# A change to a kernel

A Trainium2 kernel in raw Bass. Each change is traced through the code before it is run; then its result is given, and at the end why.

## The inputs

From the reference program:

~~~python
kernel_name = 'mk_gnn_preln_d2_gnn_r32_3b72fb'
~~~

The reference program's inputs, by name, type and shape:

~~~text
x: float32 [3125, 32]
src: int32 [103125]
dst: int32 [103125]
edge_attr_4: float32 [103125, 4]
edge_attr_8: float32 [103125, 8]
L0_gnn_W1: float32 [8, 64]
L0_gnn_b1: float32 [64]
L0_gnn_W2: float32 [64, 64]
L0_gnn_b2: float32 [64]
L0_gnn_W3: float32 [64, 256]
L0_gnn_b3: float32 [256]
L0_gnn_Ws: float32 [8, 8]
L0_gnn_Wv: float32 [8, 8]
~~~

## The kernel

This version passes the check below. Parts that the changes do not touch are left out, as marked.

~~~python
from contextlib import ExitStack
import concourse.bass as bass
from concourse import mybir
F32 = mybir.dt.float32
BF16 = mybir.dt.bfloat16
FP16 = mybir.dt.float16
I32 = mybir.dt.int32
ALU = mybir.AluOpType
ACT = mybir.ActivationFunctionType
X = mybir.AxisListType.X
P = 128
N, F, E = 3125, 32, 103125
MUL, HR, NB = 8, 64, 8
NTP = 4 * MUL * MUL
TG = 8
TH = TG // 2
GROUPS = 102
TILES = GROUPS * TG
BLOCKS = -(-N // P)
LAST = N - (BLOCKS - 1) * P
WT = 8
WG = 64
US = MUL + 1
VEC = 3 * US * MUL
MV = VEC + MUL
KEYS = BLOCKS * WT
COLS = BLOCKS * P
ACOLS = 3136
# ... lines 29 to 35 stand in the diff
C_VEC = C_MSG / 3.0 ** 0.5
C_SELF = MUL ** -0.5
def build(nc, x, src, dst, first, sh, rad, w1, w2, w3, bias12, b3, wself, perm, ident, spread, out):
    h_table = nc.dram_tensor("h_table", (COLS, F), F32, kind="Internal").ap()
    msg_table = nc.dram_tensor("msg_table", (GROUPS, P, TG * F), F32, kind="Internal").ap()
    ctx = ExitStack()
    with ctx:
        def sb(name, shape, dt):
            return ctx.enter_context(nc.sbuf_tensor(name, shape, dt))
        def sem(name):
            return ctx.enter_context(nc.semaphore(name))
        ps = ctx.enter_context(nc.psum_tensor("ps", [P, 8, 512], F32))
# ... lines 48 to 50 left out
        agg_ps = ps[0:WG, 7, 0:MV]
        turn_ps = ps[0:F, 7, 256:256 + WG]
        counts = sb("counts", [P, BLOCKS, ACOLS], FP16)
        packed = sb("packed", [P, COLS], F32)
        agg_t = packed[0:F, :]
        rad_sb = packed[32:32 + 2 * NB, 0:2048].rearrange("p (s n) -> p s n", s=4)
        w1_sb = packed[32:32 + 2 * NB, 2048:2048 + P]
# ... lines 58 to 63 stand in the diff
        w3_sb = sb("w3_sb", [P, NTP], F32)
        b12_sb = sb("b12_sb", [P, 2], F32)
        b3_rows = sb("b3_rows", [P, NTP], BF16)
        ones_bf = sb("ones_bf", [P, P], BF16)
        wself_sb = sb("wself_sb", [F, F], F32)
        perm_sb = sb("perm_sb", [F, F], F32)
        iota_a = sb("iota_a", [P, P], FP16)
# ... lines 71 to 79 left out
        hot = sb("hot", [P, TH * P + TH * KEYS + TG * WG], F32)
# ... lines 81 to 83 left out
        work = sb("work", [P, TH * 192 + TG * MV], F32)
        prod_s = work[:, 0:TH * 192].rearrange("p (t n) -> p t n", t=TH)
        terms = work[:, TH * 192:].rearrange("p (t n) -> p t n", t=TG)
        vec_terms = terms[:, :, 0:VEC].rearrange("p t (i n) -> p t i n", i=3)
        t01 = sb("t01", [P, TH, MUL], F32)
        agg_sb = sb("agg_sb", [WG, F], F32)
        ident_w = sb("ident_w", [WG, WG], F32)
        stage = sb("stage", [P, 2, 2, KEYS], FP16)
# ... lines 92 to 97 stand in the diff
        scratch_f = carve(early, 4 * TILES, TILES)
        x_in, h_in, xc_in, sq_in = (nodes(carve(early, 5 * TILES + k * NF, NF)) for k in range(4))
        free = counts[:, 0:EARLY, :].rearrange("p a b -> p (a b)").bitcast(F32)
        iota_all = free[:, 0:ACOLS]
        oh_all = free[:, ACOLS:3 * ACOLS].rearrange("p (s n) -> p s n", s=2)
        rows = free[:, 3 * ACOLS:3 * ACOLS + 4 * TG * (F + 1)].rearrange("p (s t f) -> p s t f", s=4, t=TG)
# ... lines 104 to 117 stand in the diff
        s_iota = sem("s_iota")
        s_b3 = sem("s_b3")
        s_b3rows = sem("s_b3rows")
        s_htab = sem("s_htab")
        s_ht = sem("s_ht")
        s_htc = sem("s_htc")
        s_self = sem("s_self")
        s_selfc = sem("s_selfc")
        s_rad = [sem(f"s_rad{k}") for k in range(4)]
        s_sh = [sem(f"s_sh{k}") for k in range(4)]
        s_gather = [sem(f"s_gather{k}") for k in range(4)]
        s_idx = [sem(f"s_idx{k}") for k in range(4)]
        s_dot = sem("s_dot")
        s_prep = sem("s_prep")
        s_l1, s_y1, s_l2, s_y2 = sem("s_l1"), sem("s_y1"), sem("s_l2"), sem("s_y2")
        s_tpw, s_prod, s_sum, s_msg, s_whole = sem("s_tpw"), sem("s_prod"), sem("s_sum"), sem("s_msg"), sem("s_whole")
        s_cur, s_dist, s_lane, s_key, s_place = sem("s_cur"), sem("s_dist"), sem("s_lane"), sem("s_key"), sem("s_place")
        s_addc = sem("s_addc")
# ... lines 136 to 142 stand in the diff
        s_ready, s_all, s_scat, s_scats, s_sumst, s_spread = (sem("s_ready"), sem("s_all"), sem("s_scat"), sem("s_scats"),
                                                              sem("s_sumst"), sem("s_spread"))
        s_rows = [sem(f"s_rows{k}") for k in range(4)]
        s_grows = [sem(f"s_grows{k}") for k in range(4)]
        s_layer0, s_cleared, s_alliota = sem("s_layer0"), sem("s_cleared"), sem("s_alliota")
# ... lines 148 to 155 stand in the diff
                for k in range(1, 5):
                    step(4 * i + k, k % 4, i + 1 + k // 4, False, False)
            step(GROUPS - 1, 1, (GROUPS - 2) // 4 + 1, False, True)
        def dense(eng):
            eng.wait_ge(s_dense, 1)
            return nc.values_load(dense_sb[0:1, 0:1], engines=[eng.engine], min_val=0, max_val=1,
                                  skip_runtime_bounds_check_because="a comparison's result")
        def general(eng):
            return 1 - dense(eng)
# ... lines 165 to 173 left out
        def _(sp):
            full = BLOCKS - 1
            sp.wait_ge(s_init, 1)
            sp.dma_start(x_in[:, 0:full, :], x[0:full * P, :].rearrange("(b p) f -> p b f", p=P)).then_inc(s_x, 16)
            sp.dma_start(x_in[0:LAST, full, :], x[full * P:N, :]).then_inc(s_x, 16)
            sp.dma_start(ident_sb, ident).then_inc(s_in, 16)
            sp.dma_start(ident_w[:, :], ident[0:WG, 0:WG]).then_inc(s_in, 16)
            for to, fr in ((w1_sb, w1), (w2_sb[:, :], w2), (w3_sb[:, :], w3), (b12_sb[:, :], bias12),
                           (wself_sb[:, :], wself), (perm_sb[:, :], perm)):
                sp.dma_start(to, fr).then_inc(s_in, 16)
# ... lines 184 to 193 left out
            sp.dma_start(h_table.rearrange("(b p) f -> p b f", p=P), h_in).then_inc(s_htab, 16)
# ... lines 195 to 210 left out
            loads(GROUPS - 5, 1, 1, False, True)
            with sp.If(general(sp)):
                sp.wait_ge(s_stored, 16 * GROUPS)
                sp.wait_ge(s_ready, 1)
                def fetch(g, slot, use, first_step, last):
                    if not first_step:
# ... lines 217 to 244 stand in the diff
                pool.sem_inc(s_go, 1)
                for t in range(TG):
                    nc.gpsimd.indirect_dma_start(
                        h_src[:, slot % 2, t, :], None, h_table,
                        bass.IndirectOffsetOnAxis(ap=idx_sb[:, slot, t:t + 1], axis=0)).then_inc(s_gather[slot], 16)
            def prepare(g, slot, use, first_step, last):
                if not last:
# ... lines 252 to 254 left out
                pool.wait_ge(s_gather[slot], 16 * TG * use)
                pool.wait_ge(s_sh[slot], 16 * use)
# ... lines 257 to 263 left out
                nc.gpsimd.tensor_tensor(both, hv, sh1.unsqueeze(3).to_broadcast((P, TG, 3, MUL)), ALU.mult).then_inc(s_dot, 1)
# ... lines 265 to 267 left out
                nc.gpsimd.tensor_tensor(lhs_s[:, slot % 2, :, 8:16], both[:, :, 0, :], both[:, :, 1, :], ALU.add).then_inc(s_dot, 1)
                pool.wait_ge(s_dot, 3 * g + 2)
                nc.gpsimd.tensor_tensor(lhs_s[:, slot % 2, :, 8:16], lhs_s[:, slot % 2, :, 8:16], both[:, :, 2, :], ALU.add).then_inc(s_dot, 1)
                pool.wait_ge(s_dot, 3 * g + 3)
                nc.gpsimd.tensor_tensor(both, hv, sh0.unsqueeze(3).to_broadcast((P, TG, 3, MUL)), ALU.mult).then_inc(s_prep, 1)
# ... lines 273 to 278 stand in the diff
                    if not first_step:
                        pool.wait_ge(s_scats, TILES + TG * g - 3 * TG)
                    nc.gpsimd.tensor_copy(idx_sb[:, slot, :], src_all[:, bass.ds(g * TG, TG)]).then_inc(s_fetch, 1)
                    pool.wait_ge(s_fetch, g + 1)
                    pool.sem_inc(s_go, 1)
# ... lines 284 to 288 left out
        @block.tensor
        def _(pe):
            pe.wait_ge(s_in, 16 * 10)
# ... lines 292 to 305 stand in the diff
            def layer1(g, slot, use):
                pe.wait_ge(s_rad[slot], 16 * use)
                pe.wait_ge(s_y2, g)
                nc.tensor.matmul(mlp_ps, w1_sb, rad_sb[:, slot, :], start=True, stop=True).then_inc(s_l1, 1)
            def layer2(g, slot):
                pe.wait_ge(s_y1, g + 1)
                nc.tensor.matmul(mlp_ps, w2_sb[:, :], y2[:, slot % 2, :], start=True, stop=True).then_inc(s_l2, 1)
            def weights(g, slot, half, first_step):
                pe.wait_ge(s_y2, g + 1)
                if not first_step:
                    pe.wait_ge(s_prod, 2 * g + half - 1)
                q = slice(64 * half, 64 * half + 64)
                for two in range(2):
                    nc.tensor.matmul(tpw_ps[:, half, two * 512:two * 512 + 512], ones_bf[q, :],
                                     b3_rows[q, :].unsqueeze(1).to_broadcast((64, 2, NTP)), start=True, stop=False)
                    for t in (2 * two, 2 * two + 1):
                        m = nc.tensor.matmul(tpw_ps[:, half, t * NTP:(t + 1) * NTP], y2[q, slot % 2, t * P:(t + 1) * P],
                                             w3_sb[q, :], start=False, stop=(t == 2 * two + 1))
                m.then_inc(s_tpw, 1)
            def count_pairs(g, half, first_step):
                pairs = (2 * half, 2 * half + 1)
                pe.wait_ge(s_lane, 2 * g + half + 1)
                pe.wait_ge(s_key, 2 * g + half + 1)
                for pair in pairs:
                    if not (first_step and pair < 2):
                        pe.wait_ge(s_stage, 4 * g + pair - 1)
                    for t in (2 * pair, 2 * pair + 1):
                        m = nc.tensor.matmul(cnt_ps[:, pair % 2, (t % 2) * KEYS:(t % 2 + 1) * KEYS],
                                             oh_a[:, half, t % TH, :], oh_k[:, half, t % TH, :], start=True, stop=True)
                    m.then_inc(s_cnt, 1)
            def aggregate(g, half):
                pe.wait_ge(s_msg, 2 * g + half + 1)
                pe.wait_ge(s_place, 2 * g + half + 1)
                if half == 0:
                    pe.wait_ge(s_aggadd, g + 1)
                for t in range(half * TH, half * TH + TH):
                    m = nc.tensor.matmul(agg_ps, oh_w[:, t, :], terms[:, t, :], start=(t == 0), stop=(t == TG - 1))
# ... lines 343 to 348 stand in the diff
                if not last:
                    layer1(g + 1, (slot + 1) % 4, use + (slot == 3))
                weights(g, slot, 1, first_step)
                if not last:
                    layer2(g + 1, (slot + 1) % 4)
            def scatter(landed, done):
                def sum_rows(g, slot, use, first_step, last):
                    pe.wait_ge(landed[slot], use * (16 if landed is s_rows else 16 * TG))
                    for t in range(TG):
                        pe.wait_ge(s_all, done + TG * g + t + 1)
                        for b in range(BANKS):
                            m = nc.tensor.matmul(ps[0:F + 1, b, 0:BANK], rows[:, slot, t, :], oh_all[:, t % 2, b * BANK:(b + 1) * BANK],
                                                 start=(first_step and t == 0), stop=(last and t == TG - 1))
                        m.then_inc(s_scats, 1)
                every_group(pe, sum_rows)
                pe.wait_ge(s_scats, done + TILES)
                pe.sem_inc(s_scat, 1)
# ... lines 366 to 386 stand in the diff
                every_group(pe, only_weights)
                pe.wait_ge(s_prod, 2 * GROUPS)
                scatter(s_rows, 0)
            pe.wait_ge(s_layer0, 1)
            for b in range(BLOCKS):
                m = nc.tensor.matmul(ps[:, b // 16, (b % 16) * F:(b % 16 + 1) * F], agg_t[:, b * P:(b + 1) * P], perm_sb[:, :],
# ... lines 393 to 432 stand in the diff
                    act.wait_ge(s_tpw, 2 * g - 2)
                nc.scalar.activation(y2[:, slot % 2, :], mlp_ps, ACT.Silu, bias=b12_sb[:, 0:1]).then_inc(s_y1, 1)
# ... lines 435 to 437 left out
            def lanes(g, slot, half, first_step):
                act.wait_ge(s_cur, g + 1)
                if not first_step:
                    act.wait_ge(s_cnt, 4 * g + 2 * half - 2)
                for k in range(TH):
                    m = nc.scalar.activation(oh_a[:, half, k, :], iota_a[:, :], ACT.Abs, scale=-1.0,
                                             bias=cur[:, slot % 2, 0, half * TH + k:half * TH + k + 1])
                m.then_inc(s_dist, 1)
                act.wait_ge(s_dist, 2 * g + half + 1)
                nc.scalar.activation(oh_a[:, half, :, :], oh_a[:, half, :, :], ACT.Relu, scale=-1.0, bias=1.0).then_inc(s_lane, 1)
            def unload(g, half, first_step):
                for pair in (2 * half, 2 * half + 1):
                    act.wait_ge(s_cnt, 4 * g + pair + 1)
                    if not (first_step and pair < 2):
# ... lines 452 to 464 stand in the diff
            def only_silu(g, slot, use, first_step, last):
                if not last:
                    silu1(g + 1, (slot + 1) % 4, first_step)
                    silu2(g + 1, (slot + 1) % 4)
                act.wait_ge(s_whole, g + 1)
# ... lines 470 to 480 stand in the diff
            def link(ins):
# ... lines 482 to 509 stand in the diff
            nc.vector.tensor_scalar(w3_sb[:, 128:NTP], w3_sb[:, 128:NTP], C_MSG, None, ALU.mult)
            nc.vector.tensor_scalar(wself_sb[:, :], wself_sb[:, :], C_SELF, None, ALU.mult)
            nc.vector.tensor_scalar(b3_f[:, 1, 0:64], b3_f[:, 0, 0:64], C_MSG, None, ALU.mult)
            nc.vector.tensor_scalar(b3_f[:, 1, 64:128], b3_f[:, 0, 64:128], C_VEC, None, ALU.mult)
            link(nc.vector.tensor_scalar(b3_f[:, 1, 128:NTP], b3_f[:, 0, 128:NTP], C_MSG, None, ALU.mult))
# ... lines 515 to 519 left out
            nc.vector.tensor_tensor(b3_parts[:, 2, :], b3_f[:, 0, :], b3_parts[:, 1, :], ALU.subtract).then_inc(s_b3, 1)
# ... lines 521 to 532 left out
            nc.vector.tensor_reduce(chk[:, 3:4], tables[:, 2:3, :], X, ALU.min)
            link(nc.vector.tensor_tensor(scratch_f[:, 0:TILES - SPAN + 1], first_bc[:, SPAN - 1:TILES],
                                         first_bc[:, 0:TILES - SPAN + 1], ALU.subtract))
            link(nc.vector.tensor_reduce(chk[:, 4:5], scratch_f[:, 0:TILES - SPAN + 1], X, ALU.min))
            for k, (op, bound) in enumerate(((ALU.is_le, WT - 1), (ALU.is_ge, 0), (ALU.is_le, WG - 1), (ALU.is_ge, 0), (ALU.is_ge, 1))):
                nc.vector.tensor_scalar(chk[:, k:k + 1], chk[:, k:k + 1], float(bound), None, op)
            link(nc.vector.memset(chk[:, 6:7], 1.0))
# ... lines 540 to 550 stand in the diff
                dve.wait_ge(s_cur, g + 1)
                if not first_step:
                    dve.wait_ge(s_cnt, 4 * g + 2 * half - 2)
                for k in range(TH):
                    t = half * TH + k
                    m = nc.vector.tensor_scalar(oh_k[:, half, k, :], iota_k[:, :], cur[:, slot % 2, 1, t:t + 1], None, ALU.is_equal)
                m.then_inc(s_key, 1)
            def places(g, slot, half, first_step):
                if not first_step:
                    dve.wait_ge(s_agg, 2 * g + half - 1)
                ts = slice(half * TH, half * TH + TH)
                nc.vector.tensor_tensor(oh_w[:, ts, :], iota_w[:, :].unsqueeze(1).to_broadcast((P, TH, WG)),
                                        cur[:, slot % 2, 2, ts].unsqueeze(2).to_broadcast((P, TH, WG)), ALU.is_equal).then_inc(s_place, 1)
            def products(g, slot, half, first_step, between):
                ts = slice(half * TH, half * TH + TH)
                w = tpw_ps[:, half, :].rearrange("p (t n) -> p t n", n=NTP)
                if half == 0:
                    dve.wait_ge(s_prep, g + 1)
                dve.wait_ge(s_tpw, 2 * g + half + 1)
                if not (first_step and half == 0):
                    dve.wait_ge(s_sum, 2 * g + half)
                nc.vector.tensor_tensor(prod_s.rearrange("p t (u w) -> p t u w", w=MUL),
                                        w[:, :, 0:192].rearrange("p t (u w) -> p t u w", w=MUL),
                                        lhs_s[:, slot % 2, ts, :].unsqueeze(3).to_broadcast((P, TH, 24, MUL)), ALU.mult)
                between(0)
                for i in range(3):
                    m = nc.vector.tensor_tensor(vec_terms[:, ts, i, 0:64].rearrange("p t (u w) -> p t u w", w=MUL),
                                                w[:, :, 192:256].rearrange("p t (u w) -> p t u w", w=MUL),
                                                lhs_v[:, slot % 2, ts, i, :].unsqueeze(3).to_broadcast((P, TH, MUL, MUL)), ALU.mult)
                    if i < 2:
                        between(i + 1)
                m.then_inc(s_prod, 1)
                between(3)
            def scalar_sums(g, half):
                ts = slice(half * TH, half * TH + TH)
                dve.wait_ge(s_prod, 2 * g + half + 1)
                nc.vector.tensor_reduce(t01[:, :, :], prod_s[:, :, 128:192].rearrange("p t (u w) -> p t w u", w=MUL), X, ALU.add).then_inc(s_t01, 1)
                nc.vector.tensor_reduce(terms[:, ts, VEC:MV], prod_s[:, :, 0:128].rearrange("p t (u w) -> p t w u", w=MUL), X, ALU.add).then_inc(s_sum, 1)
            def vector_part(g, slot, half):
                ts = slice(half * TH, half * TH + TH)
                dve.wait_ge(s_t01, 2 * g + half + 1)
                nc.vector.tensor_tensor(vec_terms[:, ts, :, 64:72], t01[:, :, :].unsqueeze(2).to_broadcast((P, TH, 3, MUL)),
                                        sh_sb[:, slot, ts, 1:4].unsqueeze(3).to_broadcast((P, TH, 3, MUL)), ALU.mult).then_inc(s_msg, 1)
            def add_count(g, t, base):
                dve.wait_ge(s_stage, 4 * g + t // 2 + 1)
                dve.wait_ge(s_addc, TG * g + t)
                to = counts[:, :, bass.ds(base, WT)]
                nc.vector.tensor_tensor(to, to, stage[:, t // 2 % 2, t % 2, :].rearrange("p (b w) -> p b w", w=WT), ALU.add).then_inc(s_addc, 1)
            def reduce_aggregate(g):
                dve.wait_ge(s_agg, 2 * g + 2)
                nc.vector.tensor_copy(agg_sb[:, 0:MUL], agg_ps[:, VEC:MV])
                nc.vector.tensor_reduce(agg_sb[:, MUL:F].rearrange("p (i w) -> p i w", i=3),
                                        agg_ps[:, 0:VEC].rearrange("p (i u w) -> p i w u", i=3, u=US), X, ALU.add).then_inc(s_aggred, 1)
            def add_aggregate(g, base):
                dve.wait_ge(s_turn, g + 1)
                dve.wait_ge(s_aggadd, g + 1)
                to = agg_t[:, bass.ds(base, WG)]
                nc.vector.tensor_tensor(to, to, turn_ps, ALU.add).then_inc(s_aggadd, 1)
            def bases_of(tile, n):
                return nc.values_load_multi_w_load_instructions(
                    first_sb[0:1, bass.ds(tile, n)], engines=[mybir.EngineType.DVE], min_val=0, max_val=N,
                    skip_runtime_bounds_check_because="destinations are node numbers, and the padding's is N")[1]
            def nothing(k):
                pass
            def step(g, slot, use, first_step, last):
                if first_step:
                    late, now, before = nothing, bases_of(0, TH), None
# ... lines 618 to 624 stand in the diff
                        dve.wait_ge(s_place, 2 * g)
# ... lines 626 to 643 stand in the diff
                    vector_part(g, slot, half)
                dve.wait_ge(s_msg, 2 * g + 2)
# ... lines 646 to 648 left out
                nc.vector.tensor_copy(msg[:, :, 0:MUL], terms[:, :, VEC:MV])
# ... lines 650 to 652 left out
                m.then_inc(s_whole, 1)
            def all_places(done):
                def tiles(g, slot, use, first_step, last):
# ... lines 656 to 658 left out
                    for t in range(TG):
                        if not (first_step and t < 2):
                            dve.wait_ge(s_scats, done + TG * g + t - 1)
                        nc.vector.tensor_scalar(oh_all[:, t % 2, :], iota_all, cur[:, 0, 0, t:t + 1], None, ALU.is_equal).then_inc(s_all, 1)
# ... lines 663 to 672 stand in the diff
                for t in range(TH, TG):
                    add_count(GROUPS - 1, t, bases[t])
                add_aggregate(GROUPS - 1, bases[0])
                dve.wait_ge(s_aggadd, GROUPS + 1)
            with dve.Else():
                every_group(dve, only_messages)
                dve.wait_ge(s_prep, GROUPS)
                nc.vector.memset(rows[:, :, :, F:F + 1], 1.0).then_inc(s_ready, 1)
                dve.wait_ge(s_alliota, 1)
                all_places(0)
                dve.wait_ge(s_scat, 1)
                for b in range(BANKS):
                    m = nc.vector.tensor_tensor(agg_t[:, b * BANK:(b + 1) * BANK], agg_t[:, b * BANK:(b + 1) * BANK],
                                                ps[0:F, b, 0:BANK], ALU.add)
                m.then_inc(s_aggadd, 1)
                dve.wait_ge(s_aggadd, 1)
            dve.sem_inc(s_layer0, 1)
            n_fin = [0]
            def then(ins):
# ... lines 692 to 724 stand in the diff
    import concourse.bacc as bacc
    from concourse.bass_utils import run_bass_kernel_spmd
    f32, i32 = np.float32, np.int32
    padded = TILES * P
    def pad(a, fill=0):
        a = np.asarray(a)
        to = np.full((padded,) + a.shape[1:], fill, a.dtype)
# ... lines 732 to 749 left out
    wself[0:MUL, 0:MUL] = L0_gnn_Ws
    perm[range(MUL), range(MUL)] = 1
    for i in range(3):
        wself[MUL + i:F:3, MUL + i * MUL:MUL + (i + 1) * MUL] = L0_gnn_Wv
# ... lines 754 to 760 stand in the diff
        "perm": perm, "ident": np.eye(P, dtype=f32), "spread": spread,
    }
    nc = bacc.Bacc("TRN2", target_bir_lowering=False, num_devices=1)
    args = [nc.dram_tensor(n, a.shape, mybir.dt.from_np(a.dtype), kind="ExternalInput").ap() for n, a in arrays.items()]
    out = nc.dram_tensor("out_0", (N, F), F32, kind="ExternalOutput").ap()
    build(nc, *args, out)
    return run_bass_kernel_spmd(nc, [arrays], core_ids=[0]).results[0]["out_0"]
~~~

## The check

Each version is built for the chip and then run in the instruction-level simulator with its race detector on. The run must end, and the outputs must be finite and agree with the reference within bounds. A version can fail by a data race, a semaphore race, a deadlock, NaN or inf, wrong values, a read of memory that it has not written, or a refusal by the build. The simulator fills memory that was never written with NaN and refuses most reads of bytes that still belong to an earlier tile.

## Change 1, to the kernel above

~~~diff
--- before.py
+++ after.py
@@ -29,7 +29,11 @@
 NF = BLOCKS * F
 SPAN = 16
 BANKS, BANK = 7, ACOLS // 7
-PARTS = 3 * F + 1
+PARTS = 2 * F + 1
+BB = 7
+HALF = 12
+LOW = 2048.0
+POOL_ROWS, ACT_ROWS = 9, 9
 EARLY = 19
 EPS = 1e-5
 C_MSG = (2.0 * MUL) ** -0.5 / 16.0 ** 0.5
@@ -58,6 +62,7 @@
         first_sb = packed[64:65, 0:TILES].bitcast(I32)
         tables = sb("tables", [P, 3, TILES], FP16)
         stat = sb("stat", [P, 4, BLOCKS], F32)
+        zero = sb("zero", [P, 1], F32)
         checks = sb("checks", [P, 8], F32)
         dense_sb = sb("dense_sb", [1, 1], I32)
         w2_sb = sb("w2_sb", [P, P], F32)
@@ -92,6 +97,8 @@
         early = counts[:, EARLY:BLOCKS, :].rearrange("p a b -> p (a b)").bitcast(F32)
         def carve(flat, start, n):
             return flat[:, start:start + n]
+        def cleared(first_row, end):
+            return counts[:, first_row:end, :].rearrange("p a b -> p (a b)").bitcast(F32)
         def nodes(flat):
             return flat.rearrange("p (b f) -> p b f", f=F)
         src_all, dst_all, first_bc, scratch_i = (carve(early, k * TILES, TILES).bitcast(I32) for k in range(4))
@@ -104,14 +111,17 @@
         msg = free[:, 4 * ACOLS - TG * F:4 * ACOLS].rearrange("p (t f) -> p t f", t=TG)
         sums_t = free[0:F + 1, 4 * ACOLS:5 * ACOLS]
         spread_sb = free[0:F + 1, 5 * ACOLS:5 * ACOLS + PARTS]
+        x_turned = nodes(carve(early, 5 * TILES + 4 * NF + P + 2 * NTP + 3 * NTP // 2, NF))
         ident_sb = carve(early, 5 * TILES + 4 * NF, P)
         b3_f = carve(early, 5 * TILES + 4 * NF + P, 2 * NTP)[0:1, :].rearrange("p (a n) -> p a n", a=2)
         b3_parts = carve(early, 5 * TILES + 4 * NF + P + 2 * NTP, 3 * NTP // 2)[0:1, :].bitcast(BF16).rearrange("p (a n) -> p a n", a=3)
         x_1, h_1, xc_1 = (nodes(carve(work[:, :], k * NF, NF)) for k in range(3))
         sq_1 = nodes(y2[:, :, :].rearrange("p a b -> p (a b)")[:, 0:NF])
-        parts = hot.bitcast(BF16)[:, 0:BLOCKS * PARTS].rearrange("p (b f) -> p b f", f=PARTS)
+        parts = hot.bitcast(FP16)[:, 0:BLOCKS * PARTS].rearrange("p (b f) -> p b f", f=PARTS)
         s_in = sem("s_in")
         s_x = sem("s_x")
+        s_zero = sem("s_zero")
+        s_turned = sem("s_turned")
         s_root = sem("s_root")
         s_edges = sem("s_edges")
         s_init = sem("s_init")
@@ -136,7 +146,8 @@
         s_t01 = sem("s_t01")
         s_cnt, s_stage = sem("s_cnt"), sem("s_stage")
         s_agg, s_aggred, s_turn, s_aggadd = sem("s_agg"), sem("s_aggred"), sem("s_turn"), sem("s_aggadd")
-        s_x1, s_fin, s_parts, s_mean, s_res, s_out = (sem("s_x1"), sem("s_fin"), sem("s_parts"), sem("s_mean"),
+        s_turning = sem("s_turning")
+        s_x1, s_x1c, s_fin, s_parts, s_mean, s_res, s_out = (sem("s_x1"), sem("s_x1c"), sem("s_fin"), sem("s_parts"), sem("s_mean"),
                                                       sem("s_res"), sem("s_out"))
         s_check, s_verdict, s_dense = sem("s_check"), sem("s_verdict"), sem("s_dense")
         s_stored = sem("s_stored")
@@ -148,8 +159,11 @@
         s_h1 = sem("s_h1")
         s_fetch, s_go = sem("s_fetch"), sem("s_go")
         block = ctx.enter_context(nc.Block())
+        def result_ps(b):
+            return ps[:, b // BB, (b % BB) * PARTS:(b % BB + 1) * PARTS]
         S_VAR = 7
         S_H = 13
+        S_HALF = 14
         def every_group(eng, step):
             step(0, 0, 1, True, False)
             with eng.Fori(0, (GROUPS - 2) // 4) as i:
@@ -217,28 +231,23 @@
                         sp.wait_ge(s_scats, TG * g - 3 * TG)
                     sp.dma_start(rows[:, slot, :, 0:F], msg_table[bass.ds(g, 1), :, :].rearrange("a p (t f) -> (a p) t f", f=F)).then_inc(s_rows[slot], 16)
                 fetch_groups(sp, fetch)
-            sp.wait_ge(s_layer0, 1)
-            sp.dma_start(x_1[:, 0:full, :], x[0:full * P, :].rearrange("(b p) f -> p b f", p=P)).then_inc(s_x, 16)
-            sp.wait_ge(s_mean, 1)
-            sp.dma_start(x_1[0:LAST, full, :], x[full * P:N, :]).then_inc(s_x, 16)
             with sp.If(general(sp)):
                 sp.dma_start(spread_sb, spread).then_inc(s_spread, 16)
-                sp.wait_ge(s_h1, 1)
+                sp.wait_ge(s_h1, 2)
                 sp.dma_start(h_table.rearrange("(b p) f -> p b f", p=P), h_1).then_inc(s_htab, 16)
-            sp.wait_ge(s_res, 1)
-            sp.dma_start(out[0:full * P, :].rearrange("(b p) f -> p b f", p=P), h_1[:, 0:full, :]).then_inc(s_out, 16)
+            for k, b in enumerate(range(0, full, BB)):
+                sp.wait_ge(s_res, k + 1)
+                n = min(BB, full - b)
+                sp.dma_start(out[b * P:(b + n) * P, :].rearrange("(b p) f -> p b f", p=P), h_1[:, b:b + n, :]).then_inc(s_out, 16)
             sp.dma_start(out[full * P:N, :], h_1[0:LAST, full, :]).then_inc(s_out, 16)
-            sp.wait_ge(s_out, 32)
+            sp.wait_ge(s_out, 16 * (-(-full // BB) + 1))
             sp.wait_ge(s_htab, 16)
         @block.gpsimd
         def _(pool):
             nc.gpsimd.iota(iota_a[:, :], pattern=[[1, P]], base=0, channel_multiplier=0, allow_small_or_imprecise_dtypes=True).then_inc(s_iota, 1)
             nc.gpsimd.iota(iota_k[:, :], pattern=[[1, KEYS]], base=0, channel_multiplier=0, allow_small_or_imprecise_dtypes=True).then_inc(s_iota, 1)
             nc.gpsimd.iota(iota_w[:, :], pattern=[[1, WG]], base=0, channel_multiplier=0, allow_small_or_imprecise_dtypes=True).then_inc(s_iota, 1)
-            pool.wait_ge(s_dense, 1)
-            with pool.If(general(pool)):
-                nc.gpsimd.iota(iota_all, pattern=[[1, ACOLS]], base=0, channel_multiplier=0,
-                               allow_small_or_imprecise_dtypes=True).then_inc(s_alliota, 1)
+            nc.gpsimd.memset(cleared(0, POOL_ROWS), 0.0).then_inc(s_cleared, 1)
             pool.wait_ge(s_htab, 16)
             def gather(slot, use):
                 pool.wait_ge(s_idx[slot], 16 * use)
@@ -273,6 +282,9 @@
             gather(0, 1)
             every_group(pool, prepare)
             with pool.If(general(pool)):
+                pool.wait_ge(s_cleared, 3)
+                nc.gpsimd.iota(iota_all, pattern=[[1, ACOLS]], base=0, channel_multiplier=0,
+                               allow_small_or_imprecise_dtypes=True).then_inc(s_alliota, 1)
                 pool.wait_ge(s_htab, 32)
                 pool.wait_ge(s_scats, TILES)
                 def regather(g, slot, use, first_step, last):
@@ -292,14 +304,19 @@
             pe.wait_ge(s_init, S_H)
             for b in range(BLOCKS):
                 m = nc.tensor.matmul(ps[0:F, b // 4, (b % 4) * P:(b % 4 + 1) * P], h_in[:, b, :], ident_sb, start=True, stop=True)
-            m.then_inc(s_ht, 1)
-            pe.wait_ge(s_htc, 1)
+                if b % 4 == 3 or b == BLOCKS - 1:
+                    m.then_inc(s_ht, 1)
             pe.wait_ge(s_init, S_H + 1)
-            for c in range(-(-COLS // 512)):
-                n = min(512, COLS - c * 512)
-                m = nc.tensor.matmul(ps[0:F, c, 0:n], wself_sb[:, :], agg_t[:, c * 512:c * 512 + n], start=True, stop=True)
-            m.then_inc(s_self, 1)
-            pe.wait_ge(s_selfc, 1)
+            pe.wait_ge(s_turned, 2)
+            for c in range(BANKS):
+                pe.wait_ge(s_htc, c + 1)
+                n = min(4, BLOCKS - 4 * c)
+                nc.tensor.matmul(ps[0:F, c, 0:n * P], wself_sb[:, :], agg_t[:, c * 512:c * 512 + n * P], start=True, stop=False)
+                for k in range(n):
+                    m = nc.tensor.matmul(ps[0:F, c, k * P:(k + 1) * P], x_turned[:, 4 * c + k, :], ident_sb,
+                                         start=False, stop=(k == n - 1))
+                m.then_inc(s_self, 1)
+            pe.wait_ge(s_selfc, BANKS)
             pe.wait_ge(s_check, 1)
             nc.tensor.matmul(ps[0:1, 7, 0:1], checks[:, 5:6], checks[:, 6:7], start=True, stop=True).then_inc(s_verdict, 1)
             pe.wait_ge(s_b3rows, 16 * 6)
@@ -343,6 +360,7 @@
                 m.then_inc(s_agg, 1)
             def turn(g):
                 pe.wait_ge(s_aggred, g + 1)
+                pe.sem_inc(s_turning, 1)
                 nc.tensor.matmul(turn_ps, agg_sb[:, :], ident_w[:, :], start=True, stop=True).then_inc(s_turn, 1)
             def only_weights(g, slot, use, first_step, last):
                 weights(g, slot, 0, first_step)
@@ -366,21 +384,23 @@
             def step(g, slot, use, first_step, last):
                 weights(g, slot, 0, first_step)
                 if not first_step:
+                    aggregate(g - 1, 0)
+                count_pairs(g, 0, first_step)
+                if not last:
+                    layer1(g + 1, (slot + 1) % 4, use + (slot == 3))
+                weights(g, slot, 1, first_step)
+                if not first_step:
                     aggregate(g - 1, 1)
-                count_pairs(g, 0, first_step)
-                if not last:
-                    layer1(g + 1, (slot + 1) % 4, use + (slot == 3))
+                if not last:
+                    layer2(g + 1, (slot + 1) % 4)
+                count_pairs(g, 1, first_step)
                 if not first_step:
                     turn(g - 1)
-                weights(g, slot, 1, first_step)
-                if not last:
-                    layer2(g + 1, (slot + 1) % 4)
-                aggregate(g, 0)
-                count_pairs(g, 1, first_step)
             layer1(0, 0, 1)
             layer2(0, 0)
             with pe.If(dense(pe)):
                 every_group(pe, step)
+                aggregate(GROUPS - 1, 0)
                 aggregate(GROUPS - 1, 1)
                 turn(GROUPS - 1)
             with pe.Else():
@@ -393,40 +413,57 @@
                                      start=True, stop=True)
             m.then_inc(s_x1, 1)
             with pe.If(dense(pe)):
-                pe.wait_ge(s_parts, 1)
-                for b in range(BLOCKS):
-                    cols = min(P, ACOLS - b * P)
-                    for k in range(BLOCKS):
-                        m = nc.tensor.matmul(ps[0:cols, b // 5, (b % 5) * PARTS:(b % 5 + 1) * PARTS], counts[:, k, b * P:b * P + cols],
-                                             parts[:, k, :], start=(k == 0), stop=(k == BLOCKS - 1))
-                m.then_inc(s_fin, 1)
+                halves = ((0, HALF), (HALF, BLOCKS))
+                for part, (k0, k1) in enumerate(halves):
+                    pe.wait_ge(s_parts, part + 1)
+                    if part == 0:
+                        pe.wait_ge(s_x1c, 1)
+                    for b in (*range(BLOCKS - 2), BLOCKS - 1, BLOCKS - 2):
+                        cols = min(P, ACOLS - b * P)
+                        closes = part == 1 and (b % BB == BB - 1 or b == BLOCKS - 2)
+                        for k in range(k0, k1):
+                            m = nc.tensor.matmul(result_ps(b)[0:cols], counts[:, k, b * P:b * P + cols],
+                                                 parts[:, k, :], start=(b % BB == 0 and k == 0),
+                                                 stop=(closes and k == BLOCKS - 1))
+                        if closes:
+                            m.then_inc(s_fin, 1)
             with pe.Else():
-                pe.wait_ge(s_mean, 2)
+                pe.wait_ge(s_x1c, 1)
+                pe.wait_ge(s_parts, 2)
                 scatter(s_grows, TILES)
                 pe.wait_ge(s_sumst, 1)
                 pe.wait_ge(s_spread, 16)
                 for b in range(BLOCKS):
                     cols = min(P, ACOLS - b * P)
-                    m = nc.tensor.matmul(ps[0:cols, b // 5, (b % 5) * PARTS:(b % 5 + 1) * PARTS], sums_t[:, b * P:b * P + cols],
-                                         spread_sb, start=True, stop=True)
-                m.then_inc(s_fin, 1)
+                    m = nc.tensor.matmul(result_ps(b)[0:cols], sums_t[:, b * P:b * P + cols], spread_sb, start=True, stop=True)
+                    if b % BB == BB - 1 or b == BLOCKS - 1:
+                        m.then_inc(s_fin, 1)
         @block.scalar
         def _(act):
             def root(variance_ready, count):
                 act.wait_ge(variance_ready, count)
                 nc.scalar.activation(stat[:, 1, :], stat[:, 3, :], ACT.Sqrt).then_inc(s_root, 1)
+            def clear(first_row, end):
+                n = (end - first_row) * ACOLS // 2
+                return nc.scalar.copy(cleared(first_row, end), zero[:, :].to_broadcast((P, n)))
+            act.wait_ge(s_zero, 1)
+            before = 2
+            clear(POOL_ROWS, POOL_ROWS + before)
+            act.wait_ge(s_x, 32)
+            nc.scalar.copy(x_turned[:, :, 0:MUL], x_in[:, :, 0:MUL]).then_inc(s_turned, 1)
+            nc.scalar.copy(x_turned[:, :, MUL:F].rearrange("p b (i w) -> p b i w", i=3),
+                           x_in[:, :, MUL:F].rearrange("p b (w i) -> p b i w", i=3)).then_inc(s_turned, 1)
             root(s_init, S_VAR)
+            clear(POOL_ROWS + before, POOL_ROWS + ACT_ROWS).then_inc(s_cleared, 1)
             act.wait_ge(s_in, 16 * 10)
-            act.wait_ge(s_ht, 1)
-            for b in range(0, BLOCKS, 4):
-                n = min(4, BLOCKS - b) * P
-                m = nc.scalar.copy(agg_t[:, b * P:b * P + n], ps[0:F, b // 4, 0:n])
-            m.then_inc(s_htc, 1)
-            act.wait_ge(s_self, 1)
-            for c in range(-(-COLS // 512)):
-                n = min(512, COLS - c * 512)
-                m = nc.scalar.copy(agg_t[:, c * 512:c * 512 + n], ps[0:F, c, 0:n])
-            m.then_inc(s_selfc, 1)
+            for b in range(BANKS):
+                act.wait_ge(s_ht, b + 1)
+                n = min(4, BLOCKS - 4 * b) * P
+                nc.scalar.copy(agg_t[:, b * 512:b * 512 + n], ps[0:F, b, 0:n]).then_inc(s_htc, 1)
+            for c in range(BANKS):
+                act.wait_ge(s_self, c + 1)
+                n = min(4, BLOCKS - 4 * c) * P
+                nc.scalar.copy(agg_t[:, c * 512:c * 512 + n], ps[0:F, c, 0:n]).then_inc(s_selfc, 1)
             def silu1(g, slot, first_step):
                 act.wait_ge(s_l1, g + 1)
                 if not first_step:
@@ -452,13 +489,13 @@
                         act.wait_ge(s_addc, TG * g + 2 * pair - 2)
                     nc.scalar.copy(stage[:, pair % 2, :, :].rearrange("p a b -> p (a b)"), cnt_ps[:, pair % 2, :]).then_inc(s_stage, 1)
             def step(g, slot, use, first_step, last):
-                lanes(g, slot, 0, first_step)
                 unload(g, 0, first_step)
                 if not last:
                     silu1(g + 1, (slot + 1) % 4, first_step)
                 lanes(g, slot, 1, first_step)
                 if not last:
                     silu2(g + 1, (slot + 1) % 4)
+                    lanes(g + 1, slot + 1, 0, False)
                 unload(g, 1, first_step)
             silu1(0, 0, True)
             silu2(0, 0)
@@ -470,11 +507,16 @@
                 act.dma_start(msg_table[bass.ds(g, 1), :, :].rearrange("a p n -> (a p) n"),
                               msg[:, :, :].rearrange("p t f -> p (t f)")).then_inc(s_stored, 16)
             with act.If(dense(act)):
+                lanes(0, 0, 0, True)
                 every_group(act, step)
             with act.Else():
                 every_group(act, only_silu)
                 act.wait_ge(s_stored, 16 * GROUPS)
-            root(s_mean, S_VAR + 1)
+            act.wait_ge(s_x1, 1)
+            nc.scalar.copy(carve(work[:, :], 0, NF), ps[:, 0:2, :].rearrange("p a b -> p (a b)")[:, 0:NF]).then_inc(s_x1c, 1)
+            for k, (b0, b1) in enumerate(((0, HALF), (HALF, BLOCKS))):
+                act.wait_ge(s_mean, k * S_HALF + S_VAR - 1)
+                nc.scalar.activation(stat[:, 1, b0:b1], stat[:, 3, b0:b1], ACT.Sqrt).then_inc(s_root, 1)
         @block.vector
         def _(dve):
             n_init = [0]
@@ -482,28 +524,32 @@
                 n_init[0] += 1
                 ins.then_inc(s_init, 1)
                 dve.wait_ge(s_init, n_init[0])
-            def layer_norm(of, to, xc, sq, step, layer):
-                step(nc.vector.tensor_reduce(stat[:, 0, :], of, X, ALU.add))
-                step(nc.vector.tensor_scalar(stat[:, 1, :], stat[:, 0, :], 1.0 / F, None, ALU.mult))
-                step(nc.vector.tensor_tensor(xc, of, stat[:, 1, :].unsqueeze(2).to_broadcast((P, BLOCKS, F)), ALU.subtract))
+            def layer_norm(of, to, xc, sq, step, root, b0, b1):
+                def st(k):
+                    return stat[:, k, b0:b1]
+                def wide(k):
+                    return st(k).unsqueeze(2).to_broadcast((P, b1 - b0, F))
+                of, to, xc, sq = (a[:, b0:b1, :] for a in (of, to, xc, sq))
+                step(nc.vector.tensor_reduce(st(0), of, X, ALU.add))
+                step(nc.vector.tensor_scalar(st(1), st(0), 1.0 / F, None, ALU.mult))
+                step(nc.vector.tensor_tensor(xc, of, wide(1), ALU.subtract))
                 step(nc.vector.tensor_tensor(sq, xc, xc, ALU.mult))
-                step(nc.vector.tensor_reduce(stat[:, 2, :], sq, X, ALU.add))
-                step(nc.vector.tensor_scalar(stat[:, 3, :], stat[:, 2, :], 1.0 / F, EPS, ALU.mult, ALU.add))
-                dve.wait_ge(s_root, layer)
-                step(nc.vector.reciprocal(stat[:, 0, :], stat[:, 1, :]))
-                step(nc.vector.tensor_tensor(stat[:, 2, :], stat[:, 0, :], stat[:, 0, :], ALU.mult))
-                step(nc.vector.tensor_tensor(stat[:, 2, :], stat[:, 2, :], stat[:, 3, :], ALU.mult))
-                step(nc.vector.tensor_scalar(stat[:, 2, :], stat[:, 2, :], -0.5, 1.5, ALU.mult, ALU.add))
-                step(nc.vector.tensor_tensor(stat[:, 0, :], stat[:, 0, :], stat[:, 2, :], ALU.mult))
-                step(nc.vector.scalar_tensor_tensor(out=to, in0=xc, scalar=0.0,
-                                                    in1=stat[:, 0, :].unsqueeze(2).to_broadcast((P, BLOCKS, F)),
-                                                    op0=ALU.max, op1=ALU.mult))
+                step(nc.vector.tensor_reduce(st(2), sq, X, ALU.add))
+                step(nc.vector.tensor_scalar(st(3), st(2), 1.0 / F, EPS, ALU.mult, ALU.add))
+                dve.wait_ge(s_root, root)
+                step(nc.vector.reciprocal(st(0), st(1)))
+                step(nc.vector.tensor_tensor(st(2), st(0), st(0), ALU.mult))
+                step(nc.vector.tensor_tensor(st(2), st(2), st(3), ALU.mult))
+                step(nc.vector.tensor_scalar(st(2), st(2), -0.5, 1.5, ALU.mult, ALU.add))
+                step(nc.vector.tensor_tensor(st(0), st(0), st(2), ALU.mult))
+                step(nc.vector.scalar_tensor_tensor(out=to, in0=xc, scalar=0.0, in1=wide(0), op0=ALU.max, op1=ALU.mult))
             link(nc.vector.memset(x_in[:, BLOCKS - 1:BLOCKS, :], 0.0))
-            nc.vector.memset(counts[:, 0:EARLY, :].rearrange("p a b -> p (a b)").bitcast(F32), 0.0)
+            nc.vector.memset(zero[:, :], 0.0).then_inc(s_zero, 1)
+            nc.vector.memset(cleared(POOL_ROWS + ACT_ROWS, EARLY), 0.0).then_inc(s_cleared, 1)
             nc.vector.memset(ones_bf[:, :], 1.0)
             nc.vector.memset(b3_rows[:, :], 0.0).then_inc(s_b3, 1)
             dve.wait_ge(s_x, 32)
-            layer_norm(x_in, h_in, xc_in, sq_in, link, 1)
+            layer_norm(x_in, h_in, xc_in, sq_in, link, 1, 0, BLOCKS)
             dve.wait_ge(s_in, 16 * 10)
             nc.vector.tensor_scalar(w3_sb[:, 0:64], w3_sb[:, 0:64], C_MSG, None, ALU.mult)
             nc.vector.tensor_scalar(w3_sb[:, 64:128], w3_sb[:, 64:128], C_VEC, None, ALU.mult)
@@ -540,11 +586,12 @@
             nc.vector.tensor_reduce(chk[:, 5:6], chk[:, 0:5], X, ALU.min).then_inc(s_check, 1)
             dve.wait_ge(s_verdict, 1)
             nc.vector.tensor_scalar(dense_sb[:, :], ps[0:1, 7, 0:1], P - 0.5, None, ALU.is_ge).then_inc(s_dense, 1)
-            dve.wait_ge(s_ht, 1)
+            dve.wait_ge(s_self, BANKS)
             dve.wait_ge(s_htab, 16)
             dve.wait_ge(s_b3rows, 16 * 6)
             dve.wait_ge(s_b3, 4)
             dve.wait_ge(s_iota, 3)
+            dve.wait_ge(s_cleared, 3)
             def current(g, slot):
                 nc.vector.tensor_copy(cur[:, slot % 2, :, :], tables[:, :, bass.ds(g * TG, TG)]).then_inc(s_cur, 1)
             def keys(g, slot, half, first_step):
@@ -618,7 +665,6 @@
                 else:
                     bases = bases_of(TG * g - TG, TG + TH)
                     late, now, before = bases[TH:TG], bases[TG:], bases[0]
-                keys(g, slot, 0, first_step)
                 if not last:
                     if not first_step:
                         dve.wait_ge(s_lane, 2 * g)
@@ -626,18 +672,24 @@
                     current(g + 1, slot + 1)
                 places(g, slot, 0, first_step)
                 products(g, slot, 0, first_step, nothing if first_step else lambda k: add_count(g - 1, TH + k, late[k]))
+                keys(g, slot, 1, first_step)
                 scalar_sums(g, 0)
-                keys(g, slot, 1, first_step)
+                places(g, slot, 1, first_step)
                 vector_part(g, slot, 0)
-                if not first_step:
-                    reduce_aggregate(g - 1)
-                places(g, slot, 1, first_step)
-                products(g, slot, 1, first_step, lambda k: add_count(g, k, now[k]))
+                def others(k):
+                    add_count(g, k, now[k])
+                    if k == 0 and not first_step:
+                        reduce_aggregate(g - 1)
+                products(g, slot, 1, first_step, others)
+                if not last:
+                    keys(g + 1, slot + 1, 0, False)
                 if not first_step:
                     add_aggregate(g - 1, before)
                 scalar_sums(g, 1)
                 vector_part(g, slot, 1)
             def only_messages(g, slot, use, first_step, last):
+                if not first_step:
+                    dve.wait_ge(s_whole, g)
                 for half in range(2):
                     products(g, slot, half, first_step, nothing)
                     scalar_sums(g, half)
@@ -663,10 +715,11 @@
                 every_group(dve, tiles)
             with dve.If(dense(dve)):
                 dve.wait_ge(s_dense, 1)
-                nc.vector.memset(early, 0.0).then_inc(s_cleared, 1)
-                dve.wait_ge(s_cleared, 1)
+                nc.vector.tensor_copy(early, zero[:, :].to_broadcast((P, (BLOCKS - EARLY) * ACOLS // 2))).then_inc(s_cleared, 1)
+                dve.wait_ge(s_cleared, 4)
                 dve.sem_inc(s_aggadd, 1)
                 current(0, 0)
+                keys(0, 0, 0, True)
                 every_group(dve, step)
                 bases = bases_of(TILES - TG, TG)
                 reduce_aggregate(GROUPS - 1)
@@ -692,33 +745,32 @@
                 n_fin[0] += 1
                 ins.then_inc(s_mean, 1)
                 dve.wait_ge(s_mean, n_fin[0])
-            then(nc.vector.memset(x_1[:, BLOCKS - 1:BLOCKS, :], 0.0))
-            dve.wait_ge(s_x1, 1)
-            dve.wait_ge(s_x, 64)
-            x_flat, flat = carve(work[:, :], 0, NF), ps[:, 0:2, :].rearrange("p a b -> p (a b)")[:, 0:NF]
-            then(nc.vector.tensor_tensor(x_flat, x_flat, flat, ALU.add))
-            layer_norm(x_1, h_1, xc_1, sq_1, then, 2)
-            dve.sem_inc(s_h1, 1)
-            nc.vector.memset(parts[:, :, 3 * F:PARTS], 1.0)
-            then(nc.vector.tensor_copy(parts[:, :, 0:F], h_1))
-            then(nc.vector.tensor_tensor(xc_1, h_1, parts[:, :, 0:F], ALU.subtract))
-            then(nc.vector.tensor_copy(parts[:, :, F:2 * F], xc_1))
-            nc.vector.tensor_tensor(parts[:, :, 2 * F:3 * F], xc_1, parts[:, :, F:2 * F], ALU.subtract).then_inc(s_parts, 1)
+            dve.wait_ge(s_x1c, 1)
+            nc.vector.memset(parts[:, :, 2 * F:PARTS], 1.0)
+            for k, (b0, b1) in enumerate(((0, HALF), (HALF, BLOCKS))):
+                layer_norm(x_1, h_1, xc_1, sq_1, then, k + 2, b0, b1)
+                dve.sem_inc(s_h1, 1)
+                then(nc.vector.tensor_copy(parts[:, b0:b1, 0:F], h_1[:, b0:b1, :]))
+                then(nc.vector.tensor_tensor(xc_1[:, b0:b1, :], h_1[:, b0:b1, :], parts[:, b0:b1, 0:F], ALU.subtract))
+                nc.vector.tensor_scalar(parts[:, b0:b1, F:2 * F], xc_1[:, b0:b1, :], LOW, None, ALU.mult).then_inc(s_parts, 1)
             with dve.If(general(dve)):
                 all_places(TILES)
                 dve.wait_ge(s_scat, 2)
+                dve.wait_ge(s_parts, 2)
                 for b in range(BANKS):
                     m = nc.vector.tensor_copy(sums_t[:, b * BANK:(b + 1) * BANK], ps[0:F + 1, b, 0:BANK])
                 m.then_inc(s_sumst, 1)
-            dve.wait_ge(s_fin, 1)
-            for b in range(5):
-                v = ps[:, b, 0:5 * PARTS].rearrange("p (b f) -> p b f", f=PARTS)
-                nc.vector.tensor_reduce(h_1[:, 5 * b:5 * b + 5, :], v[:, :, 0:3 * F].rearrange("p b (s f) -> p b f s", s=3), X, ALU.add)
-                m = nc.vector.tensor_scalar(stat[:, 0, 5 * b:5 * b + 5].unsqueeze(2), v[:, :, 3 * F:PARTS], 1.0, None, ALU.max)
-            then(m)
-            then(nc.vector.reciprocal(stat[:, 1, :], stat[:, 0, :]))
-            then(nc.vector.tensor_tensor(h_1, h_1, stat[:, 1, :].unsqueeze(2).to_broadcast((P, BLOCKS, F)), ALU.mult))
-            nc.vector.tensor_tensor(h_1, h_1, x_1, ALU.add).then_inc(s_res, 1)
+            for bank, b0 in enumerate(range(0, BLOCKS, BB)):
+                b1 = min(b0 + BB, BLOCKS)
+                dve.wait_ge(s_fin, bank + 1)
+                v = ps[:, bank, 0:(b1 - b0) * PARTS].rearrange("p (b f) -> p b f", f=PARTS)
+                of, mean = stat[:, 0, b0:b1], stat[:, 1, b0:b1]
+                nc.vector.tensor_scalar(xc_1[:, b0:b1, :], v[:, :, F:2 * F], 1.0 / LOW, None, ALU.mult)
+                then(nc.vector.tensor_scalar(of.unsqueeze(2), v[:, :, 2 * F:PARTS], 1.0, None, ALU.max))
+                nc.vector.reciprocal(mean, of)
+                then(nc.vector.tensor_tensor(h_1[:, b0:b1, :], xc_1[:, b0:b1, :], v[:, :, 0:F], ALU.add))
+                then(nc.vector.tensor_tensor(h_1[:, b0:b1, :], h_1[:, b0:b1, :], mean.unsqueeze(2).to_broadcast((P, b1 - b0, F)), ALU.mult))
+                nc.vector.tensor_tensor(h_1[:, b0:b1, :], h_1[:, b0:b1, :], x_1[:, b0:b1, :], ALU.add).then_inc(s_res, 1)
 def kernel(x, src, dst, edge_attr_4, edge_attr_8, L0_gnn_W1, L0_gnn_b1, L0_gnn_W2, L0_gnn_b2, L0_gnn_W3, L0_gnn_b3,
            L0_gnn_Ws, L0_gnn_Wv):
     import numpy as np
@@ -754,7 +806,7 @@
         perm[range(MUL + i * MUL, MUL + (i + 1) * MUL), range(MUL + i, F, 3)] = 1
     spread = np.zeros((F + 1, PARTS), f32)
     spread[range(F), range(F)] = 1
-    spread[F, 3 * F] = 1
+    spread[F, 2 * F] = 1
     arrays = {
         "x": np.asarray(x), "src": src_p, "dst": dst_p, "first": np.ascontiguousarray(dst_p[0:1, :]), "sh": sh_p, "rad": rad_p,
         "w1": w1, "w2": w2, "w3": w3, "bias12": b12, "b3": np.asarray(L0_gnn_b3).reshape(1, NTP), "wself": wself,
~~~

### Trace

1. The diff, in order.
 - Constants: PARTS 97 to 65, BB=7, HALF=12, LOW=2048.
 - New `zero` [P,1], `cleared`, `x_turned` in `early`; `parts` becomes FP16.
 - New semaphores s_zero, s_turned, s_turning, s_x1c; `result_ps`.
 - SP: x reload removed, s_h1 2, output in five DMAs.
 - Pool: memset of rows 0-8; `iota_all` moved after `prepare`.
 - PE: per-bank s_ht/s_self, x added in PSUM; loop reordered, `aggregate(g-1, ...)` in step g; counts product in two halves.
 - ACT: clears, `x_turned`, per-bank copies, `lanes` one group ahead, x_1 copy, two roots.
 - DVE: halved layer norm, `keys` ahead, `reduce_aggregate` inside `others`, per-bank finish.
 - Host: `spread[F, 2 * F]`.

2. Space and aliasing. `zero` adds one word per partition; the full SBUF sum cannot be formed because some allocations are left out. `x_turned` starts at 4080+3200+128+512+384 = 8304 and ends at 9104; `early` holds 6*3136/2 = 9408. The preceding carve, b3_parts, ends at 8304. `parts` needs 25*65 = 1625 FP16 and `hot` holds 3648. Three node arrays take 2400 of the 2560 words of `work`. All fit.

3. Clears. Pool covers rows 0-8, ACT 9-10 and 11-17, DVE row 18: all 19. The increments are Pool 1, ACT 1 (second clear), DVE 1. Does ACT's one increment cover its first clear? The Trainium skill's PSUM page calls ScalarE's queue strict FIFO, and ACT's next instructions pass through waits on later results. DVE waits for 3 before any use of `counts`, then 4 after zeroing `early`. ACT reads `zero` after s_zero.

4. Does zeroing `early` overtake a reader? DVE now waits `s_self, BANKS`, which follows every PE read of h_in, x_turned and ident_sb; x_turned follows ACT's x_in reads through s_turned. The h_table DMA is closed by `s_htab, 16` and b3 by s_b3rows.

5. First layer. PE writes banks 0-6 and increments s_ht after b=3,7,...,23,24: seven. ACT copies bank b at s_ht b+1 and raises s_htc. PE reuses bank c at s_htc c+1, so ACT is on a later bank. In bank c the wself matmul has start=True over n*128 columns; the x_turned matmuls then add onto set bits. For c=6, n=1. ACT overwrites agg_t after s_self c+1. x_turned's (i w) order matches wself's output order, and perm undoes it, so x enters once. Its padded rows are zero: `memset(x_in[...])` precedes the DMA through s_init 1. S_VAR counts memset plus six steps, 7; S_H is 13.

6. Main loop, values at general g. DVE `places(g,0)` waits s_agg 2g-1, which is `aggregate(g-1,0)`, now issued in PE step g after `weights(g,0)`. Could that circle back? `weights(g,0)` needs s_y2 g+1 and s_prod 2g-1, and the aggregate needs s_msg 2g-1, s_place 2g-1, s_aggadd g: all from step g-1. `places(g,1)` waits s_agg 2g; its aggregate follows `count_pairs(g,0)`, layer1 and `weights(g,1)`, needing s_lane and s_key 2g+1, already raised ahead in step g-1. No cycle.

7. ACT step g: `unload(g,0)` waits s_cnt 4g+1, 4g+2 and s_addc 8g-2, 8g, the latter from `products(g,0)`'s late adds. silu1 needs layer1, issued by PE before `weights(g,1)`. `lanes(g,1)` waits s_cnt 4g. silu2 needs layer2. `lanes(g+1,0)` waits s_cur g+2 and s_cnt 4g+2. `unload(g,1)` waits s_addc 8g+2 and 8g+4 from `others`, whose adds need only s_stage 4g+1 and 4g+2. DVE `keys(g+1,0)` waits s_cnt 4g+2. Every value is reachable.

8. Buffers in that loop. `current(g+1)` overwrites the cur slot of g-1 after s_lane 2g and s_place 2g; keys of g-1 were issued before those places on the same FIFO. terms and oh_w halves are rewritten after the matching s_agg. Bank 7: `reduce_aggregate(g-1)` follows s_agg 2g; turn follows s_aggred g; `aggregate(g,0)` waits s_aggadd g+1, meaning `add_aggregate(g-1)`. Turn sits between no two halves of one aggregate. agg_sb is rewritten only after `add_aggregate(g-2)` saw s_turn. s_turning has no waiter, so it constrains nothing.

9. Ends of the loop. Group 0 has its half-0 keys and lanes issued before the loop with first_step True. Group 101 skips the look-ahead. PE then runs both aggregates and turn; DVE's tail waits s_agg 204. s_key and s_lane both reach 204.

10. x_1. ACT copies columns 0-799 of banks 0-1 after s_x1; PE got there through s_layer0, raised after DVE's completed last add, so `work` is idle. DVE and the dense PE branch wait s_x1c. Per half `then` is called 12+2 = 14 times; variance is number 6, so roots wait 6 and 20, and s_root 2 and 3 match `k + 2`.

11. Counts product: four banks of 7*65 = 455 columns. start occurs only at b=0,7,14,21, k=0. Do the other blocks accumulate onto old data? The PSUM page states first_mm clears the whole bank's bits over written quadrants, and all four starters write 128 partitions; the other columns overwrite first, then add. Part 1 never starts, so sums carry over. Closes are b=6,13,20,23: s_fin 4. b=24 comes before 23. `counts` and `parts` are both FP16; the residual times 2048 stays near h's size, and division by LOW restores it.

12. Block 24 covers 64 partitions, yet DVE reads 128 in bank 3. Is that never-written PSUM? The exact views of tpw_ps, mlp_ps and cnt_ps are left out, but their printed shapes fill all partitions of banks 0-6 across columns 195-259, in either branch at least for tpw and mlp. Stale finite values land only in rows past LAST=53, which are not stored.

13. Finish: DVE reads a bank after its own s_fin while PE is in later banks or, for bank 3, done. Each tensor_tensor has one PSUM input, and xc_1 and mean are ready behind `then` waits. SP stores 7,7,7,3 blocks plus the tail; s_out 80 equals five DMAs.

14. General branch. Removing `sp.wait_ge(s_layer0, 1)` lets spread land earlier, but SP already waited s_ready, itself after s_cleared 3. `iota_all` waits s_cleared 3 and does not overlap msg at 12288. The h_1 store waits s_h1 2; DVE rewrites h_1 only after gathers behind s_htab 32. spread's count column 64 matches `2 * F`.

15. The riskiest new access is the shared-bank accumulation with a single start, closed by the bank-wide bit clear and `b % BB == 0`; next is the shifted aggregate, closed by the s_agg and s_aggadd waits. No fault was found, so a pass is forecast, with the unseen PSUM views as residual doubt.

Verdict before the run: it passes the check (chance of passing: 83 in 100).

### Result

The version passed the check.

## Why change 1 passed

A near version deadlocked:

~~~text
DeadlockException: Deadlock detected!
simulate(): machine quiescent with 47 timeline(s) still parked — deadlock:
  core 0 I-2466: parked on SemWait { wait: SyncWait { sync_type: semaphore, id: 159, ant_name: Some("s_parts"), wait_mode: sem_ge_imm, wait_value: Some(2), wait_reg: None }, receive_overhead_ns: 29 }
  core 0 I-2483: parked on DeviceAc
~~~

From that version to this one:

~~~diff
--- before.py
+++ after.py
@@ -164,5 +164,5 @@
         S_VAR = 7
         S_H = 13
-        S_HALF = 15
+        S_HALF = 14
         def every_group(eng, step):
             step(0, 0, 1, True, False)
@@ -419,11 +419,12 @@
                     if part == 0:
                         pe.wait_ge(s_x1c, 1)
-                    for b in range(BLOCKS):
+                    for b in (*range(BLOCKS - 2), BLOCKS - 1, BLOCKS - 2):
                         cols = min(P, ACOLS - b * P)
+                        closes = part == 1 and (b % BB == BB - 1 or b == BLOCKS - 2)
                         for k in range(k0, k1):
                             m = nc.tensor.matmul(result_ps(b)[0:cols], counts[:, k, b * P:b * P + cols],
                                                  parts[:, k, :], start=(b % BB == 0 and k == 0),
-                                                 stop=(part == 1 and k == BLOCKS - 1 and (b % BB == BB - 1 or b == BLOCKS - 1)))
-                        if part == 1 and (b % BB == BB - 1 or b == BLOCKS - 1):
+                                                 stop=(closes and k == BLOCKS - 1))
+                        if closes:
                             m.then_inc(s_fin, 1)
             with pe.Else():
~~~

The likeliest break is the handshake between the two square roots on ACT and the halved layer norm on DVE. `then` raises s_mean once per call: twelve calls in `layer_norm`, then the `tensor_copy` and the `tensor_tensor`, so 14 per half. The variance is the sixth call, so the counts to meet are 6 and 20.

ACT waits `k * S_HALF + S_VAR - 1`. With `S_HALF = 14` that gives 6 and 20.

The near version had 15, so its second root waited for 21. DVE stops at 20, in `dve.wait_ge(s_root, root)` with root 3, and s_root stays at 2. The second `parts` increment never comes. The message shows it: one instruction is parked on "s_parts" with wait_value Some(2), likely PE's `pe.wait_ge(s_parts, part + 1)`.

The other hunk puts block 24 before block 23 and moves the closing `stop` and increment from block 24 to block 23.

The rule comes from the code: a wait's value must not exceed the increments the producer can make before it waits in turn for something that comes only after that wait, and here it must equal the count at the variance. In the dense branch a pass also rests on the single start per bank, where the PSUM page says first_mm clears bits over the whole bank in the written quadrants.

On a chip. No chip run of this version is shown, and a pass in the simulator leaves that open.

The trace in hindsight. Step 10 decided it: 12+2 = 14 calls, roots at 6 and 20, s_root 2 and 3; all recount correctly.

Step 3, "before any use of `counts`": false. DVE clears row 18 and uses x_in and h_in in `early`, rows 19 to 24 of `counts`, before that wait. The count tables themselves are used only after it.

Step 11, "four banks of 7*65 = 455 columns": false for bank 3, which holds blocks 21 to 24, 4*65 = 260 columns.

Step 5, "so ACT is on a later bank": false for bank 6, the last. At s_htc 7 ACT has ended that loop, and its next copies read banks from 0 on, each after its own s_self.

Step 7, "need only s_stage 4g+1 and 4g+2": false by a harmless omission. Each add also waits for s_addc, which DVE's own earlier adds raise.

Step 13, "Each tensor_tensor has one PSUM input": false. Of the three per bank only the first, which adds `v[:, :, 0:F]`, reads PSUM; the other two read none.

Step 12 rests on the left-out PSUM views. The pass settles, for the simulator's dense or general path that ran, that the unstored rows caused no refused read. The other branch is not shown to have run.

To carry over. When a layer norm is split into halves that hand over to another engine by counted semaphore values, recount the increments per half, including calls outside the shared function, and compare each wait with that count.
